# A change to a kernel

A Trainium2 kernel in raw Bass. Each change is traced through the code before it is run; then its result is given, and at the end why.

## The inputs

The reference program's inputs, by name, type and shape:

~~~text
x: float32 [6250, 128]
src: int32 [200000]
dst: int32 [200000]
edge_weight: float32 [200000]
L0_gnn_weight: float32 [3, 128, 128]
L0_gnn_w_ih: float32 [384, 128]
L0_gnn_w_hh: float32 [384, 128]
L0_gnn_b_ih: float32 [384]
L0_gnn_b_hh: float32 [384]
L1_gnn_W0: float32 [128, 128]
L1_gnn_b0: float32 [128]
L1_gnn_W1: float32 [128, 128]
L1_gnn_b1: float32 [128]
L1_gnn_W2: float32 [128, 128]
L1_gnn_b2: float32 [128]
~~~

## The kernel

This version passes the check below. Parts that the changes do not touch are left out, as marked.

~~~python
from contextlib import ExitStack
import concourse.bass as bass
from concourse import mybir
F32 = mybir.dt.float32
I32 = mybir.dt.int32
I16 = mybir.dt.int16
F16 = mybir.dt.float16
BF16 = mybir.dt.bfloat16
ALU = mybir.AluOpType
ACT = mybir.ActivationFunctionType
P = 128
N_NODES = 6250
# ... lines 13 to 28 left out
SUB = GW // 4
PARTS = GW // SUB
# ... lines 31 to 34 left out
SLAB_TILES = [(0, 13), (13, 25), (25, 37), (37, 49)]
SLABS = len(SLAB_TILES)
SHORT = SLAB_TILES[-1][1] - SLAB_TILES[-1][0]
assert all(h1 - h0 == SHORT for h0, h1 in SLAB_TILES[1:])
PIECES = 2
SH = 13
RUN_SPANS = 4
RUN = 224
RUN_BASE = N_EDGES - P * RUN
RUN_BUFS = 16
STORE = 4
STORES = RUN // STORE
STORE_TURNS = RUN_BUFS // STORE
assert STORES % STORE_TURNS == 0 and STORES * STORE == RUN
NO_SUM = P * RUN
# ... lines 50 to 55 left out
WIN = 2
# ... lines 57 to 59 left out
LANES = SPAN_PAIRS
GATHERS = NODES // WIN // LANES
WINDOWS = GATHERS * LANES
FOREIGN = P
LEAP = 336
REACH = 416
LEAPS = -(-N_EDGES // LEAP)
LAST_LEAP = (N_EDGES - REACH) // LEAP
assert LAST_LEAP * LEAP + REACH == N_EDGES and REACH >= LEAP + SHARE
AHEAD_SPANS = 4
# ... lines 70 to 82 stand in the diff
UNIT = BATCH
UNIT_WINDOWS = [(0, 5), (5, 10), (10, 14)]
UNIT_BANKS = [0, 2, 5]
UNITS = len(UNIT_WINDOWS)
# ... lines 87 to 92 stand in the diff
RZ_GATES_AT, IH_GATES_AT = 1, 2
FIRST_BATCH = 1
TURNS = {12: [(0, 4), (1, 7)], 13: [(2, 4)], 14: [(3, 4), (4, 7)], 15: [(5, 4), (6, 7)], 16: [(7, 7)], 17: [(8, 7)],
         18: [(9, 7)], 19: [(10, 7)], 20: [(11, 7)], 22: [(12, 7)]}
X_KEPT_AT = 23
PAIRS = GROUPS // 2
# ... lines 99 to 109 left out
def gnn_program(nc, x, src, dst, firsts, nodes, edges, edge_weight, gnn_w, w_ih, w_hh, b_ih, b_hh,
                W0, b0, W1, b1, W2, b2, out):
    ctx = ExitStack()
    with ctx:
# ... lines 114 to 122 left out
        sum_rows = nc.dram_tensor("sum_rows", [P * RUN + 1, P], F32).ap()
# ... lines 124 to 126 left out
        def group_slab(g, s):
            h0, h1 = SLAB_TILES[s]
            rows = adj_w[0:SIZE].rearrange("(g e) -> g e", e=PARTS * P * ROW)[bass.ds(g, 1), P * PARTS * SUB * h0:P * PARTS * SUB * h1]
            return rows.rearrange("o (p e) -> (o p) e", p=P)
        def strip_pieces(g, u):
            rows = adj_w[0:SIZE].rearrange("(g e) -> g e", e=PARTS * P * ROW)[bass.ds(g, 1), :]
            first = P * PARTS * SUB * SLAB_TILES[0][1]
            return (rows[:, 0:first].rearrange("o (s p u e) -> u (o p) s e", s=1, p=P, u=PARTS)[u],
                    rows[:, first:].rearrange("o (s p u e) -> u (o p) s e", s=SLABS - 1, p=P, u=PARTS)[u])
# ... lines 136 to 154 left out
        assert 23 * P <= ROW
        wT = sb("wT", [P, 9, P])
        run_bufs = sb("run_bufs", [P, RUN_BUFS, P])
        run_edges = sb("run_edges", [P, RUN, 3])
# ... lines 159 to 194 left out
        run_from = sb("run_from", [LANES, WIN, RUN_SPANS])
        run_last = sb("run_last", [LANES, WIN, RUN_SPANS])
        run_lane = sb("run_lane", [LANES, WIN, RUN_SPANS])
        run_mask = sb("run_mask", [LANES, WIN, RUN_SPANS])
        run_ends = sb("run_ends", [LANES, 2, WIN, RUN_SPANS], I32)
# ... lines 200 to 286 left out
        s_leap = sem("s_leap")
        s_index = sem("s_index")
        s_near = [sem(f"s_near{b}") for b in range(2)]
        s_steps = sem("s_steps")
# ... lines 291 to 312 left out
        s_bmm = sem("s_bmm")
        s_bev = sem("s_bev")
# ... lines 315 to 321 left out
        s_place = sem("s_place")
        s_none = sem("s_none")
# ... lines 324 to 327 left out
        s_stored = [sem(f"s_stored{b}") for b in range(STORE_TURNS)]
        s_ends = [sem(f"s_ends{i}") for i in range(RUN_SPANS)]
        s_last = sem("s_last")
# ... lines 331 to 341 left out
        s_mark_pool = sem("s_mark_pool")
        s_mark_pe = sem("s_mark_pe")
# ... lines 344 to 346 left out
        N_IN = 15
        N_CONST = 19
        AHEAD = 2
        KEY_STEPS = 6
        INDEX_STEPS = 3
# ... lines 352 to 361 stand in the diff
        START = 1
        FREE = 2
        SC = 8
        SC_FIRST = 11
        STAT = 2 * PT + 2
# ... lines 367 to 371 left out
        EARLY = len([j for j, (c, n) in enumerate(CHUNKS) if (c + n) * P <= DENSE * GW])
        MASK_STEPS = 5
        PLACE_STEPS = 10 + WIN * RUN_SPANS
# ... lines 375 to 393 left out
        widths = [ROWS * LANES, 2 * (2 + WPARTS) * LANES, 4 * SLOTS, 2 * 3 * SLOTS, 2 * REACH // 2, BUFS * BATCH * P // 2,
                  BUFS * BATCH * KINDS * WIDE // 2, FUSED_TILES * SPAN]
        starts_at = [sum(widths[:i]) for i in range(len(widths) + 1)]
        assert starts_at[-1] <= NODES + 6 * GW
# ... lines 398 to 400 left out
        columns = columns.bitcast(BF16).rearrange("p (b n k w t) -> p b n k w t", b=2, n=BATCHES, k=2 + WPARTS, t=2)
        edges_now = edges_now[0:LANES, :].rearrange("p (b e k) -> p b e k", b=2, k=3)
        near = near[0:LANES, :].bitcast(I16).rearrange("p (b e) -> p b e", b=2)
        hot_lo = hot_lo.bitcast(BF16).rearrange("p (b w x) -> p b w x", b=BUFS, w=BATCH)
        hot = hot.bitcast(BF16).rearrange("p (b k w x) -> p b k w x", b=BUFS, w=BATCH, k=KINDS)
        run_low = late[:, 0:RUN]
        run_nodes = run_bufs[:, 0:2, :].rearrange("p b f -> p (b f)")[:, 0:RUN]
# ... lines 408 to 410 left out
        def end_buf(span, d, part):
            return 2 * (WIN * span + d) + part
        assert end_buf(RUN_SPANS, 0, 0) <= RUN_BUFS and starts_at[-1] + P // 2 <= NODES + 6 * GW
        def sums_kept(b):
            return sum_rows[0:P * RUN, :].rearrange("(p e) f -> p e f", e=RUN)[:, STORE * b:STORE * (b + 1), :]
        def sums_made(b):
            return run_bufs[:, b % STORE_TURNS * STORE:(b % STORE_TURNS + 1) * STORE, :]
        def stored_by(turn, q):
            by_sp = [len(range(q, STORES, STORE_TURNS)), len(range(q, STORES - LAST_STORES, STORE_TURNS))]
            return 16 * sum(by_sp[min(t, 1)] for t in range(turn))
# ... lines 421 to 426 left out
        def hot_before(t, k=0):
            return BATCHES * sum(map(hot_steps, range(t))) + k * hot_steps(t)
        def evicted(t, k=0):
            return UNITS * (EV + BATCHES * sum(map(evictions, range(t))) + k * evictions(t))
        def column_steps(t):
            return COL_STEPS if has_weights(t) else 2
        def columns_before(t):
            return sum(map(column_steps, range(t)))
        def gates_at(t):
# ... lines 436 to 445 stand in the diff
            v = columns[:, par, k, kind, :, :].rearrange("p w (o t) -> p w o t", o=1)
            return v.to_broadcast([P, BATCH, width // 2, 2])
        def every_window(iota, width):
            return iota[:, :].rearrange("p (o x t) -> p o x t", o=1, t=2).to_broadcast([P, BATCH, width // 2, 2])
        def stage(i, dt=F32):
# ... lines 451 to 474 left out
        def res_tile(t, n=1):
            return shared[:, bass.ds(t * P, n * P)]
        def group(t, g):
            return t[:, bass.ds(g * GW, GW)]
# ... lines 479 to 482 left out
        def _(sp):
# ... lines 484 to 492 left out
            sp.dma_start(sum_rows[NO_SUM:NO_SUM + 1, 0:P - 1], zeros).then_inc(s_none, 16)
            sp.dma_start(sum_rows[NO_SUM:NO_SUM + 1, P - 1:P], zeros[:, 0:1]).then_inc(s_none, 16)
            sp.wait_ge(s_wsrc, 2 * 16 * WIN)
            sp.wait_ge(s_pad, 1)
            sp.dma_start(run_edges[:, :, :].rearrange("p e k -> p (e k)").bitcast(I32),
                         edges[RUN_BASE:N_EDGES, :].rearrange("(p e) k -> p (e k)", e=RUN)).then_inc(s_list, 16)
            sp.dma_start(Y[:, 0:FULL, :], x[0:FULL * P, :].rearrange("(t p) f -> p t f", p=P)).then_inc(s_xin, 16)
            sp.dma_start(Y[0:TAIL, FULL, :], x[FULL * P:N_NODES, :]).then_inc(s_xin, 16)
            def layer_streams(adj, first, layers):
                with sp.Fori(0, layers) as l:
                    with sp.Fori(0, GROUPS) as g:
                        n = (first + l) * GROUPS + g
                        for s, (h0, h1) in enumerate(SLAB_TILES):
                            sp.wait_ge(s_used, SLABS * n + s + 1)
                            sp.dma_start(slab(s).rearrange("p u h c -> p u (h c)"),
                                         strips(adj)[:, bass.ds(PARTS * g, PARTS), h0 * SUB:h1 * SUB])\
                              .then_inc(s_slab[s], 16)
            def dense_slab(layer, g, s):
                sp.wait_ge(s_used, SLABS * (layer * DENSE + g) + s + 1)
                sp.dma_start(slab(s).rearrange("p u h c -> p (u h c)"), group_slab(g, s)).then_inc(s_slab[s], 16)
            def store_sums(turn, b):
                sp.wait_ge(s_acc, RUN * turn + STORE * (b + 1))
                sp.dma_start(sums_kept(b), sums_made(b)).then_inc(s_stored[b % STORE_TURNS], 16)
            def sums_due(slab_used):
                return [b for b in range(STORES - LAST_STORES) if max(PACE_FIRST + PACE_SLABS * STORE * (b + 1) // PACE, 0) == slab_used]
            def dense_streams(layer, first=0):
                for g in range(first, DENSE):
                    for s in range(SLABS):
                        dense_slab(layer, g, s)
                        if g or layer:
                            for b in sums_due(SLABS * (g - 1 if g else DENSE - 1) + s):
                                store_sums(1 + (layer if g else layer - 1), b)
# ... lines 525 to 528 left out
            def store_strips(t):
                span = ORDER[t]
                group, par = divmod(span, 2)
                for b in range(STRIPS_PER_GATHER):
                    done = BATCHES * t + STRIP_BATCHES * (b + 1)
                    for n in range(done - STRIP_BATCHES, done):
                        for i in rounds_at(n - STORE_LAG):
                            if i % STORE == STORE - 1:
                                store_sums(0, i // STORE)
                    sp.wait_ge(s_bev, evicted(t, STRIP_BATCHES * (b + 1)))
                    sp.dma_start(strip_rows(adj_h)[STRIPS_PER_GATHER * span + b:STRIPS_PER_GATHER * span + b + 1, :, :]
                                 .rearrange("o p e -> (o p) e"),
                                 strip_h[:, b, :, :].rearrange("p h c -> p (h c)")).then_inc(s_sh[b], 16)
                    if has_weights(t):
                        column = strip_w[:, 1 - par, b, :, :]
                        first, later = strip_pieces(group, STRIPS_PER_GATHER * par + b)
                        sp.dma_start(first, column[:, 0:SH, :].rearrange("p (s h) c -> p s (h c)", s=1))\
# ... lines 546 to 550 left out
            def spans_done():
# ... lines 552 to 555 left out
                sp.wait_ge(s_bmm, UNITS * (BUFS + BATCHES * GATHERS))
# ... lines 557 to 566 left out
            with sp.If(fits):
# ... lines 568 to 582 left out
                def stream_counts(l, i, r, s):
                    h0, h1 = HALF_TILES[s]
                    sp.wait_ge(s_used_h, HALVES * (GROUPS * l + 2 * i + r) + s + 1)
                    sp.dma_start(counts_slab(r, s)[:, :, 0:h1 - h0, :].rearrange("p u h c -> p u (h c)"),
                                 strips(adj_h)[:, bass.ds(2 * PARTS * i + PARTS * r, PARTS), h0 * SUB:h1 * SUB])\
# ... lines 588 to 594 left out
                for use, (s, r) in enumerate((s, r) for s in range(HALVES) for r in range(2)):
# ... lines 596 to 610 left out
                for c, (k0, k1) in enumerate(OUT_CHUNKS):
# ... lines 612 to 617 left out
            with sp.Else():
# ... lines 619 to 626 left out
                with sp.Fori(0, BLOCKS) as b:
                    block_edges = bass.ds(b * EB, EB)
                    sp.wait_ge(s_bv, START + BV * b)
                    cols = [(src_c, src), (dst_c, dst)]
                    for k, (t, a) in enumerate(cols):
                        sp.dma_start(t[:, :], a[block_edges].rearrange("(p o) -> p o", o=1)).then_inc(s_ld[k], 16)
                    for k, (t, a) in enumerate(((src_r, src), (dst_r, dst), (w_r, edge_weight))):
# ... lines 634 to 640 left out
                for j, (c, n) in enumerate(CHUNKS):
# ... lines 642 to 649 left out
        def _(pool):
            pool.iota(bases[:, :, 0:RUN_SPANS], pattern=[[1, WIN], [SPAN, RUN_SPANS]], base=FIRST_RUN * SPAN,
# ... lines 652 to 674 left out
            pool.iota(bases[:, :, RUN_SPANS:GATHERS], pattern=[[1, WIN], [SPAN, FIRST_RUN]], base=0,
# ... lines 676 to 678 left out
            pool.iota(own_i[:, :, 0:RUN_SPANS], pattern=[[1, WIN], [SPAN, RUN_SPANS]], base=FIRST_RUN * SPAN,
                      channel_multiplier=WIN).then_inc(s_const, 1)
            pool.iota(own_i[:, :, RUN_SPANS:GATHERS], pattern=[[1, WIN], [SPAN, FIRST_RUN]], base=0,
                      channel_multiplier=WIN).then_inc(s_const, 1)
            pool.iota(lane_firsts, pattern=[[RUN, P - 1]], base=RUN, channel_multiplier=0,
# ... lines 684 to 686 left out
            def add_own(t, par):
                pool.tensor_copy(stage(weights_now), weights_of(par)).then_inc(s_own, 1)
                for to, own in ((key_now, own_key), (lo_now, own_lo)):
                    slots = stage(to).rearrange("p (d e) -> p d e", e=SHARE)[:, :, OWN:SHARE]
                    pool.tensor_copy(slots, own[:, :, bass.ds(t, 1)]).then_inc(s_own, 1)
            def near_rows(g, buf, fetch=False):
                made = [0]
                def index_step(ins):
                    made[0] += 1
                    ins.then_inc(s_index, 1)
                    pool.wait_ge(s_index, INDEX_STEPS * g + made[0])
                    pool.sem_inc(s_mark_pool, 1)
                pool.wait_ge(s_leap, g + 1)
                pool.sem_inc(s_mark_pool, 1)
                index_step(pool.tensor_scalar(leap_f[:, :], n_leaps[:, :], -1.0, float(LAST_LEAP), ALU.add, ALU.min))
                index_step(pool.tensor_scalar(leap_i[:, buf:buf + 1], leap_f[:, :], 0.0, float(LEAP), ALU.max, ALU.mult))
                if fetch:
                    gather_near(buf)
                index_step(pool.tensor_scalar(leap_start[:, buf:buf + 1], leap_f[:, :], 0.0, float(LEAP), ALU.max, ALU.mult))
                assert made[0] == INDEX_STEPS
            def gather_near(buf):
                pool.indirect_dma_start(out=near[:, buf, :], out_offset=None,
                                        in_=nodes.rearrange("(e o) -> e o", o=1),
                                        in_offset=bass.IndirectOffsetOnAxis(ap=leap_i[:, buf:buf + 1], axis=0))\
                    .then_inc(s_near[buf], 16)
            def take_places(g, buf):
                pool.wait_ge(s_steps, WIN * (g + 1))
                pool.sem_inc(s_mark_pool, 1)
# ... lines 715 to 718 left out
                pool.tensor_scalar(take_now[:, :], steps_in[:, :], leap_start[:, buf:buf + 1], float(N_EDGES - OWN),
                                   ALU.add, ALU.min).then_inc(s_take, 1)
                pool.wait_ge(s_take, g + 1)
                pool.sem_inc(s_mark_pool, 1)
            def gather(par, d):
                pool.indirect_dma_start(out=edges_now[:, par, d * SHARE:d * SHARE + OWN, :].bitcast(I32)
# ... lines 725 to 731 stand in the diff
                    ins.then_inc(s_colv, 1)
                    pool.wait_ge(s_colv, columns_before(t) + made[0])
                    pool.sem_inc(s_mark_pool, 1)
                pool.wait_ge(s_cola, t + 1)
                pool.sem_inc(s_mark_pool, 1)
                def batches(kind):
# ... lines 738 to 743 stand in the diff
                    col_step(pool.tensor_copy(part, rest.to_broadcast([P, BATCHES, BATCH, 2])))
                    if p < WPARTS - 1:
                        col_step(pool.tensor_tensor(rest, rest, part[:, :, :, 0:1], ALU.subtract))
                assert made[0] == column_steps(t)
            for par in range(2):
                pool.memset(edges_now[:, par, :, :], 0.0).then_inc(s_zero_hot, 1)
            pool.wait_ge(s_zero_hot, 2)
            for g in range(2):
                near_rows(g, g, fetch=True)
            take_places(0, 0)
            for d in range(WIN):
                gather(0, d)
            near_rows(2, 0, fetch=True)
            pool.wait_ge(s_wsrc, 16 * WIN)
            pool.sem_inc(s_mark_pool, 1)
            take_places(1, 1)
            for d in range(WIN):
                gather(1, d)
            def fetch_round(turn, i):
                if i >= RUN_BUFS:
                    if i % STORE == 0:
                        use, q = divmod(i // STORE - STORE_TURNS, STORE_TURNS)
                        pool.wait_ge(s_stored[q], stored_by(turn, q) + 16 * (use + 1))
                    pool.wait_ge(s_acc, RUN * turn + i - RUN_BUFS + 2)
# ... lines 768 to 825 stand in the diff
            for buf in range(2):
                pool.wait_ge(s_near[buf], 16 * ((GATHERS + 4 - buf) // 2))
            def fetch_rows(layer):
                pool.wait_ge(s_rows, 2 * 16 * (layer + 1))
                if layer:
                    pool.wait_ge(s_flipr, (GROUPS - DENSE) * layer)
                else:
                    pool.wait_ge(s_fagg, GATE_ORDER.index(GATHERS - 1) + 1)
                for i in range(RUN):
                    if i and i % PACE == 0:
                        used = PACE_FIRST + PACE_SLABS * (i // PACE)
                        pool.wait_ge(s_used, SLABS * (1 + DENSE * layer) + used)
                    fetch_round(1 + layer, i)
            pool.wait_ge(s_flag, 1)
            fits = pool.value_load(flag[0:1, 0:1], min_val=0, max_val=1)
            with pool.If(fits):
# ... lines 842 to 848 stand in the diff
                    pool.wait_ge(s_bv, START + BV * (b + 1))
                    pool.sem_inc(s_mark_pool, 1)
                    for adj, val, s in ((adj_w, w_sum, s_scw), (adj_c, count, s_scc)):
                        pool.indirect_dma_start(out=adj.rearrange("(e o) -> e o", o=1),
                                                out_offset=bass.IndirectOffsetOnAxis(ap=cell[:, 0:1], axis=0),
                                                in_=val[:, :], in_offset=None, compute_op=ALU.add).then_inc(s, 16)
                    pool.wait_ge(s_scw, 16 * (b + 1))
                    pool.wait_ge(s_scc, 16 * (b + 1))
                    pool.sem_inc(s_scattered, 1)
        @block.tensor
        def _(pe):
            pe.sem_inc(s_used, SLABS)
            pe.sem_inc(s_used_h, 2 * HALVES)
            pe.sem_inc(s_evac, FREE)
            pe.sem_inc(s_act, FREE)
            pe.sem_inc(s_gate, FREE)
            for s in (s_gv, s_rz, s_n, s_ye, s_ye1, s_bv, s_scattered, s_frz, s_fgv, s_fn, s_fev, s_fgate, s_norm0, s_norm1):
                pe.sem_inc(s, START)
            pe.sem_inc(s_bmm, UNITS * BUFS)
            pe.sem_inc(s_bev, EV * UNITS)
            for s in s_sw:
                pe.sem_inc(s, 16 * PIECES)
            for s in s_sh:
                pe.sem_inc(s, 16)
            pe.sem_inc(s_cent, AHEAD)
            pe.wait_ge(s_const, N_CONST)
            def node_major(layer, w):
                for j, (c, n) in enumerate(CHUNKS):
                    pe.wait_ge(s_ye, START + NC * layer + max(j - 1, 0))
# ... lines 878 to 884 left out
                pe.wait_ge(s_ye, START + NC * layer + NC)
                pe.sem_inc(s_mark_pe, 1)
            def node_chunks(layer, lo, hi, banks):
                for j in range(lo, hi):
                    c, n = CHUNKS[j]
                    users = [i for i in range(j) if banks[i] == banks[j]]
                    if users:
                        pe.wait_ge(s_ye, START + NC * (layer - 1) + users[-1] + 1)
                    if layer == 1:
                        spans = range(c * P // SPAN, ((c + n) * P - 1) // SPAN + 1)
                        pe.wait_ge(s_fgv, START + GV * (max(map(GATE_ORDER.index, spans)) + 1))
# ... lines 896 to 912 left out
            def gates(n, par, g):
                xg = xT[:, bass.ds(g * GW, GW)]
                pe.wait_ge(s_evac, FREE + n + 1)
                pe.wait_ge(s_rz, START + 2 * n)
                pe.wait_ge(s_gv, START + GV * (n - 1) + 2 if isinstance(n, int) else START + GV * n)
# ... lines 918 to 922 left out
            def gru_layers(first, layers):
                with pe.Fori(0, layers) as l:
# ... lines 925 to 928 left out
                    pe.sem_inc(s_mark_pe, 1)
# ... lines 930 to 959 left out
            def flip_runs(layer, group):
                bank = group - DENSE
                spans = range(2 * bank, 2 * bank + 2)
                pe.wait_ge(s_joined, RUN_SPANS * (layer + 1) + spans[-1] + 1)
                pe.wait_ge(s_evac, GROUPS * layer + group - WIN + FREE + 1)
                for d in range(WIN):
                    for span in spans:
                        c = (WIN * d + span - spans[0]) * LANES
                        mm = pe.matmul(ps[:, bank, c:c + LANES], run_bufs[0:LANES, end_buf(span, d, 0), :],
# ... lines 969 to 993 left out
            def last_gru_layer():
                n0 = GROUPS
                first = EARLY
                gates(GROUPS - 1, 1, GROUPS - 1)
                node_chunks(2, 4, first, THIRD_BANKS)
                aggregate(n0, 0, slabs=range(1, 2), chunks_of=2, skipped=SKIPPED)
                node_chunks(2, first, NC, THIRD_BANKS)
# ... lines 1001 to 1043 left out
            def first_messages(lo, hi):
                for c in range(lo, hi):
                    p, part = divmod(c, 2)
# ... lines 1047 to 1078 left out
            def halves_of_group(l, i, par, parts, fresh=False):
                for s in parts:
                    h0, h1 = HALF_TILES[s]
                    pe.wait_ge(s_slab_h[HALVES * par + s], 16 * (PAIRS * l + i + 1))
                    for h in range(h0, h1):
                        if fresh and l == 0:
                            p, k = divmod(h, PT)
# ... lines 1086 to 1090 left out
                        for part in (Y_high, Y_low):
                            mm = pe.matmul(ps[:, par, 0:GW], part[:, h, :], counts_slab(par, s)[:, :, h - h0, :],
                                           start=(h == 0 and part is Y_high), stop=(h == TILES - 1 and part is Y_low))
# ... lines 1094 to 1137 left out
            def slots_to_partitions(t, n_gates=None):
# ... lines 1139 to 1141 left out
                for kind, v in enumerate((key_now, lo_now, weights_now)):
# ... lines 1143 to 1145 left out
            def build_unit(buf, a, weighted):
                w0, w1 = UNIT_WINDOWS[a]
                for w in range(w0, w1):
                    for part in range(WPARTS if weighted else 1):
                        for d in range(WIN):
# ... lines 1151 to 1155 left out
                            elif part == 0:
                                rhs = hot[slots, buf, 0:2, w, 0:TILES]
                            else:
                                rhs = hot[slots, buf, 1 + part, w, 0:TILES]
                                sums = sums[:, 1, :]
                            mm = pe.matmul(sums, hot_lo[slots, buf, w, :], rhs, start=(part == 0),
                                           stop=(not weighted or part == WPARTS - 1))
                mm.then_inc(s_bmm, 1)
            def add_tiles(strip, lo, hi):
                for h in range(lo, hi):
                    mm = pe.matmul(ps[:, AGG_BANK, 0:SPAN], Y[:, h, :],
                                   strip_w[:, bass.ds(strip, 1), :, h, :].rearrange("p o b c -> p (o b) c"),
# ... lines 1168 to 1170 left out
            def flip_run(r):
                n = GATE_ORDER.index(FIRST_RUN + r)
                pe.wait_ge(s_joined, r + 1)
                pe.wait_ge(s_fev, START + n)
                for d in range(WIN):
                    at = d * LANES
                    mm = pe.matmul(ps[:, RUN_BANK, at:at + LANES], run_bufs[0:LANES, end_buf(r, d, 0), :],
                                   ident[0:LANES, 0:LANES], start=True, stop=True)
                mm.then_inc(s_fagg, 1)
            def state_of(n):
                span = GATE_ORDER[n] if isinstance(n, int) else n
                return xT[:, bass.ds(span * SPAN, SPAN)]
# ... lines 1183 to 1210 left out
            def build_counts(t):
                pe.wait_ge(s_cola, t + 1)
                for k in range(BATCHES):
                    n = BATCHES * t + k
                    if k == TRANSPOSE_AT:
                        turned = [j for m, some in TURNS.items() for j, bank in some if m < n and bank == COLUMN_BANK]
                        if turned:
                            pe.wait_ge(s_xt, turned[-1] + 1)
                        slots_to_partitions(t + 1)
# ... lines 1220 to 1228 stand in the diff
                hot0 = hot_before(RUN_SPANS) + HOT * BATCHES * w
                ev0 = evicted(RUN_SPANS) + EV * UNITS * BATCHES * w
                pe.wait_ge(s_cola, t + 1)
                for k in range(BATCHES):
                    if k == TRANSPOSE_AT:
                        slots_to_partitions(t + 1, n_gates)
# ... lines 1235 to 1240 left out
                    for a in range(UNITS):
                        if isinstance(w, int) and w == 0 and k == 0:
                            pe.wait_ge(s_bev, ev0 - UNITS + a + 1)
                        else:
                            pe.wait_ge(s_bev, ev0 + EV * (UNITS * k - UNITS + a + 1))
                        build_unit(k % BUFS, a, True)
                    if added is not None:
                        if k == FIRST_BATCH:
                            pe.wait_ge(s_fev, START + added)
                            pe.wait_ge(s_bev, ev0)
                        if k >= FIRST_BATCH:
                            lo, hi = (TILES * (k + e - FIRST_BATCH) // (BATCHES - FIRST_BATCH) for e in range(2))
# ... lines 1253 to 1258 left out
            pe.wait_ge(s_wt, 2)
            for l, bank in enumerate((3, 5, 6)):
                pe.matmul(ps[:, bank, 0:3 * P], gw_turned[:, l, :], ih_turned, start=True, stop=True).then_inc(s_mp, 1)
            slots_to_partitions(0)
            pe.wait_ge(s_wt, 5)
# ... lines 1264 to 1271 stand in the diff
            with pe.Fori(0, FIRST_RUN // 2 - 1) as i:
                with pe.Fori(0, 2) as slot:
                    w = 2 * i + slot + 2
                    build_span(w, slot, 2 * i + slot + 1, 2 * i + slot)
            pe.wait_ge(s_fev, START + FIRST_RUN - 1)
            pe.wait_ge(s_bev, evicted(GATHERS))
            pe.wait_ge(s_cola, GATHERS + 1)
            for c, n in enumerate(range(FIRST_RUN - 2, GATHERS)):
# ... lines 1280 to 1287 left out
                if c < RUN_SPANS:
# ... lines 1289 to 1295 left out
            with pe.Else():
# ... lines 1297 to 1302 left out
                with pe.Fori(0, N_LAYERS) as l:
# ... lines 1304 to 1307 left out
                    with pe.Fori(0, GROUPS // 2) as i:
                        for par in range(2):
                            n = n0 + 2 * i + par
                            aggregate(n, par, last=False)
                            pe.matmul(ps[:, par, 0:GW], wcur[:, :], in_units(xT[:, bass.ds((2 * i + par) * GW, GW)]),
                                      start=False, stop=True).then_inc(s_agg, 1)
                layer_norm(1)
                for j, (c, n) in enumerate(CHUNKS):
# ... lines 1316 to 1322 left out
        def _(act):
# ... lines 1324 to 1327 left out
            for k, b in enumerate((b0, b1, b2)):
# ... lines 1329 to 1335 left out
            def evac_runs(layer, group):
                bank = group - DENSE
                act.wait_ge(s_flipr, 2 * layer + bank + 1)
                act.wait_ge(s_gate, GROUPS * layer + group + 1)
                act.activation(aggS[bank].rearrange("p (w d) -> p d w", d=WIN),
                               ps[:, bank, 0:GW].rearrange("p (d w) -> p d w", d=WIN), ACT.Copy).then_inc(s_evac, 1)
            def keep_rows(layer, j0, j1):
                t0, t1 = j0 * CHUNK, min(j1 * CHUNK, TILES)
                act.wait_ge(s_ye, START + NC * layer + j1)
# ... lines 1345 to 1356 left out
            def take_matrix(l):
                act.dma_start(wT[:, 0:3, :].rearrange("p (o c) f -> p o (c f)", o=1),
                              m_keep[bass.ds(l, 1)].rearrange("l p f -> p l f")).then_inc(s_mat, 16)
            def take_chunks(layer, lo, hi, banks):
                for j in range(lo, hi):
                    c, n = CHUNKS[j]
                    act.wait_ge(s_yp, NC * (layer - 1) + j + 1)
                    act.activation(Y[:, c:c + n, :], ps[:, banks[j], 0:n * P].rearrange("p (c f) -> p c f", f=P), ACT.Copy)\
                       .then_inc(s_ye, 1)
            def gru_layers(first, layers):
# ... lines 1367 to 1390 left out
            def keep_norm(p, banks):
                act.wait_ge(s_stat0, STAT * (p + 1))
                for bank, (k0, k1) in zip(banks, PAIR_CHUNKS):
                    for k in range(k0, k1):
                        act.activation(res_tile(PT * p + k), ps[:, bank, (k - k0) * P:(k - k0 + 1) * P], ACT.Identity,
                                       bias=shifts[:, k:k + 1], scale=scales[:, bass.ds(PT * p + k, 1)]).then_inc(s_norm0, 1)
            def first_highs(lo, hi):
                for c in range(lo, hi):
                    p, part = divmod(c, 2)
                    act.wait_ge(s_yp1, c + 1)
                    act.wait_ge(s_stat0, STAT * (p + 1))
                    k0, k1 = PAIR_CHUNKS[part]
# ... lines 1403 to 1433 left out
            def last_gru_layer():
                n0 = GROUPS
                first = EARLY
# ... lines 1437 to 1554 left out
            def evac_span(t):
                n_gates = gates_at(t)
                dense, par = ORDER[t], ORDER[t] % 2
                for k in range(BATCHES):
# ... lines 1559 to 1575 left out
                    b, part = divmod(k, STRIP_BATCHES)
# ... lines 1577 to 1581 left out
                    for a in range(UNITS):
                        act.wait_ge(s_bmm, UNITS * (BUFS + n) + a + 1)
                        c0, (w0, w1) = part * UNIT * WIN, UNIT_WINDOWS[a]
                        for kind, strip in enumerate(kept):
                            act.activation(strip[:, :, c0:c0 + UNIT * WIN].rearrange("p h (d j) -> p d h j", d=WIN)[:, :, :, w0:w1],
                                           psum_unit(a)[:, :, kind, :, :].rearrange("p d j h -> p d h j"), ACT.Copy)\
                               .then_inc(s_bev, 1)
# ... lines 1589 to 1648 left out
        def _(dve):
            dve.memset(Y[:, FULL, :], 0.0).then_inc(s_pad, 1)
            def take_node_major(layer):
                for j, (c, n) in enumerate(CHUNKS):
                    dve.wait_ge(s_yp, NC * layer + j + 1)
# ... lines 1654 to 1676 left out
            def mark_runs():
# ... lines 1678 to 1681 left out
                dve.tensor_tensor(ends[:, 1:RUN], run_nodes[:, 1:RUN], run_nodes[:, 0:RUN - 1], ALU.is_equal).then_inc(s_mask, 1)
            def point_runs():
                sources = run_edges[:, :, 0].bitcast(I32)
                dve.wait_ge(s_acc, RUN)
# ... lines 1686 to 1691 left out
            def place_ends():
                made = [0]
                def place_step(ins):
                    made[0] += 1
                    ins.then_inc(s_place, 1)
                    dve.wait_ge(s_place, made[0])
# ... lines 1698 to 1701 left out
                dve.wait_ge(s_start, RUN_SPANS)
# ... lines 1703 to 1721 left out
            def sum_row(turn, i):
# ... lines 1723 to 1725 left out
                dve.wait_ge(s_prod, done - turn)
# ... lines 1727 to 1732 left out
            def add_rows(layer, slot, part=range(SLOT_NEXT)):
                first = rounds_by(slot)
                for i in range(first + part.start, min(first + part.stop, rounds_by(slot + 1))):
                    row = run_bufs[:, i % RUN_BUFS, :]
                    dve.wait_ge(s_row[i % RUN_BUFS], 16 * (RUN // RUN_BUFS * (1 + layer) + i // RUN_BUFS + 1))
# ... lines 1738 to 1740 left out
            def join_ends(turn, spans):
                for span in spans:
                    dve.wait_ge(s_ends[span], 16 * 2 * WIN * (turn + 1))
                    first = end_buf(span, 0, 0)
                    both = run_bufs[0:LANES, first:first + 2 * WIN, :].rearrange("p (d h) f -> p h d f", h=2)
                    dve.tensor_tensor(both[:, 0], both[:, 0], both[:, 1], ALU.add).then_inc(s_joined, 1)
# ... lines 1747 to 1793 left out
            def statistics(p, banks):
                dve.wait_ge(s_flip0, p + 1)
                dve.wait_ge(s_norm0, START + PT * p)
                dve.sem_inc(s_mark_dve, 1)
# ... lines 1798 to 1801 left out
                dve.sem_inc(s_mark_dve, 1)
# ... lines 1803 to 1805 left out
                dve.reciprocal(scales[:, bass.ds(PT * p, PT)], deviations[:, :]).then_inc(s_stat0, 1)
                dve.wait_ge(s_stat0, STAT * p + 2 * PT + 1)
                dve.scalar_tensor_tensor(out=shifts[:, :], in0=moments[:, :, 0:1].rearrange("p k o -> p (k o)"), scalar=-1.0,
                                         in1=scales[:, bass.ds(PT * p, PT)], op0=ALU.mult, op1=ALU.mult).then_inc(s_stat0, 1)
# ... lines 1810 to 1816 left out
            def first_lows(lo, hi):
                for c in range(lo, hi):
                    p, part = divmod(c, 2)
                    k0, k1 = PAIR_CHUNKS[part]
# ... lines 1821 to 1826 left out
            def last_gru_layer():
# ... lines 1828 to 1848 left out
                join_ends(2, range(RUN_SPANS))
# ... lines 1850 to 1861 left out
            def finish(p, c):
# ... lines 1863 to 1869 left out
                dve.sem_inc(s_mark_dve, 1)
# ... lines 1871 to 1873 left out
                dve.sem_inc(s_mark_dve, 1)
# ... lines 1875 to 1881 left out
            def count_layers():
                for l in range(N_LAYERS):
                    if l:
# ... lines 1885 to 1890 left out
                        for j, (c, n) in enumerate(CHUNKS):
# ... lines 1892 to 1896 left out
                    if l < N_LAYERS - 1:
                        with dve.Fori(0, GROUPS) as g:
                            dve.wait_ge(s_act, FREE + l * GROUPS + g + 1)
                            dve.sem_inc(s_mark, 1)
                            dve.tensor_reduce(x_tops[:, bass.ds(g, 1)], group(xT, g), mybir.AxisListType.X, ALU.max)\
# ... lines 1902 to 1907 left out
                dve.wait_ge(s_stat1, STAT1 * PAIRS)
                for k in range(LAST_ACT, PT):
                    t = PT * (PAIRS - 1) + k
                    dve.tensor_scalar(res_tile(t), res_tile(t), scales[:, k:k + 1], shifts[:, k:k + 1], ALU.mult, ALU.add)\
                       .then_inc(s_norm1, 1)
# ... lines 1913 to 1930 stand in the diff
                    dve.tensor_scalar(counted[:, 0:REACH], near[:, buf, :], bases[:, d, bass.ds(g, 1)], 0.0, ALU.is_lt,
                                      ALU.add, accum_out=steps_in[:, d:d + 1]).then_inc(s_steps, 1)
            def make_keys(t, par):
                made = [OWN_TILES]
                def key_step(ins):
# ... lines 1936 to 1941 left out
                for d in range(WIN):
                    key_step(dve.tensor_scalar(by_share(stage(hits))[:, d, 0:OWN], nodes_of(par, d), bases[:, d, bass.ds(t, 1)],
                                               0.0, ALU.is_equal, ALU.add, accum_out=found[:, d, bass.ds(t, 1)]))
# ... lines 1945 to 1950 left out
                assert made[0] == OWN_TILES + KEY_STEPS
# ... lines 1952 to 1956 left out
            def first_columns():
# ... lines 1958 to 1965 left out
                for kind in range(2):
                    col_step(dve.tensor_copy(columns[:, 0, :, kind, :, :], batches(kind).to_broadcast([P, BATCHES, BATCH, 2])))
                rest = batches(2)
                for p in range(WPARTS if has_weights(0) else 0):
                    part = columns[:, 0, :, 2 + p, :, :]
                    col_step(dve.tensor_copy(part, rest.to_broadcast([P, BATCHES, BATCH, 2])))
                    if p < WPARTS - 1:
                        col_step(dve.tensor_tensor(rest, rest, part[:, :, :, 0:1], ALU.subtract))
                assert made[0] == column_steps(0)
# ... lines 1975 to 1995 left out
            def hot_span(t):
                par, n_gates = t % 2, gates_at(t)
                dve.wait_ge(s_colv, columns_before(t + 1))
                for k in range(BATCHES):
                    if k == KEYS_AT:
                        dve.wait_ge(s_colp, t + 1)
                        make_keys(t + 1, 1 - par)
                    if k == STEPS_AT:
                        count_steps(t + 2, par, t // 2 + 1)
                    if k == LEAPS_AT:
# ... lines 2006 to 2010 left out
                    n = BATCHES * t + k
                    buf = k % BUFS
                    dve.wait_ge(s_bmm, UNITS * (n + 1))
# ... lines 2014 to 2023 left out
                    sum_batch(n - SUM_LAG)
# ... lines 2025 to 2041 left out
            hot_span(0)
            hot_span(1)
            mark_runs()
            dve.wait_ge(s_wtp, 1)
            dve.tensor_tensor(brz[:, :], bih[:, 0:2], bhh[:, 0:2], ALU.add).then_inc(s_brz, 1)
# ... lines 2047 to 2056 stand in the diff
            dve.wait_ge(s_start, RUN_SPANS)
            dve.tensor_scalar(run_mask[:, :, :], run_from[:, :, :], 0.0, 0.0, ALU.is_ge, ALU.add,
                              accum_out=covered[:, 1:2]).then_inc(s_found, 1)
            dve.wait_ge(s_cov, 1)
            dve.tensor_scalar(flag[:, :], ps[0:1, COVER_BANK, 0:1], float(N_EDGES + RUN_SPANS * SPAN), None, ALU.is_equal).then_inc(s_flag, 1)
            for n in range(FIRST_RUN - 2, GATHERS):
# ... lines 2063 to 2067 left out
            with dve.If(fits):
                point_runs()
                add_rows(0, -1)
                for g in range(GROUPS):
                    if g == DENSE - 1:
                        join_ends(1, range(RUN_SPANS))
# ... lines 2074 to 2078 left out
            with dve.Else():
# ... lines 2080 to 2084 left out
                with dve.Fori(0, BLOCKS) as b:
# ... lines 2086 to 2094 left out
                    strip, major, minor, col, rep, keep, m1, m2, turn = (scal[:, i:i + 1] for i in range(9))
# ... lines 2096 to 2112 left out
                    step(dve.tensor_scalar(tjunk, thresholds[:, :], m1, 0.0, ALU.is_le, ALU.add,
                                           accum_out=turn))
                    step(dve.scalar_tensor_tensor(out=turn, in0=turn, scalar=float(-WIN * UNIT), in1=col,
                                                  op0=ALU.mult, op1=ALU.add))
                    step(dve.scalar_tensor_tensor(out=col, in0=turn, scalar=-0.5, in1=col,
# ... lines 2118 to 2130 left out
                    dve.sem_inc(s_mark_dve, 1)
                    step(dve.tensor_tensor(cell[:, :], part_i[:, 0:1], part_i[:, 1:2], ALU.add))
                    assert done[0] == BV
# ... lines 2134 to 2136 left out
                with dve.Fori(0, N_LAYERS) as l:
                    dve.wait_ge(s_evac, FREE + (N_LAYERS + l) * GROUPS)
                    dve.tensor_copy(wcur[:, :], wT[:, bass.ds(6 + l, 1), :].rearrange("p o f -> p (o f)")).then_inc(s_cur, 1)
                    dve.tensor_copy(bcur[:, :], bg[:, bass.ds(l, 1)]).then_inc(s_cur, 1)
# ... lines 2141 to 2146 left out
def kernel(**inputs):
# ... lines 2148 to 2155 left out
    inputs["edges"] = _np.stack([_np.asarray(inputs["src"]), weight_bits, _np.asarray(inputs["dst"])], axis=1)
# ... lines 2157 to 2165 left out
~~~

## The check

Each version is built for the chip and then run in the instruction-level simulator with its race detector on. The run must end, and the outputs must be finite and agree with the reference within bounds. A version can fail by a data race, a semaphore race, a deadlock, NaN or inf, wrong values, a read of memory that it has not written, or a refusal by the build. The simulator fills memory that was never written with NaN and refuses most reads of bytes that still belong to an earlier tile.

## Change 1, to the kernel above

~~~diff
--- before.py
+++ after.py
@@ -70,13 +70,10 @@
 FIRST_RUN = GATHERS - RUN_SPANS
 ORDER = [*range(FIRST_RUN, GATHERS), *range(FIRST_RUN)]
 GATE_ORDER = [*range(FIRST_RUN - 1), *range(FIRST_RUN, GATHERS), FIRST_RUN - 1]
-RUN_SLOTS = range(RUN_SPANS + 1, GATHERS - 4)
-RUN_BATCHES, RUN_PER_BATCH = 4, 3
-assert len(RUN_SLOTS) * RUN_BATCHES * RUN_PER_BATCH >= RUN
 LAST_STORES = 2
-SCALE_LAG, SUM_LAG, STORE_LAG = 3, 5, 6
-PLACE_SLOT, ENDS_SLOT = 25, 25
-LOOP_LEAD = 164
+SCALE_LAG, SUM_LAG, STORE_LAG = 2, 4, 5
+PLACE_SLOT, ENDS_SLOT = 25, 26
+MARKS_PER_BATCH = 6
 TAIL_TILES = [0, 6, 15, 24, 33, 42, TILES]
 BATCH = 14
 BUFS = 2
@@ -87,6 +84,12 @@
 WPARTS = 3
 KINDS = 1 + WPARTS
 SPAN = WIN * LANES
+RUN_SLOTS = range(RUN_SPANS + 1, GATHERS - 3)
+BATCH_ROWS = [2, 2, 1, 1, 2, 1, 0, 2]
+MORE_AT, MORE_EVERY = 6, 5
+SLOT_ROWS = [[n + (k == MORE_AT and s % MORE_EVERY == 0) for k, n in enumerate(BATCH_ROWS)] for s in range(len(RUN_SLOTS))]
+assert sum(map(sum, SLOT_ROWS)) == RUN
+ENDS = 2 * WIN * RUN_SPANS
 STRIP_BATCHES = SUB // WIN // BATCH
 STRIPS_PER_GATHER = SPAN // SUB
 BATCHES = STRIPS_PER_GATHER * STRIP_BATCHES
@@ -352,10 +355,10 @@
         OWN_TILES = 4
         COL_STEPS = 2 * WPARTS + 1
         HOT = 3
-        KEYS_AT, STEPS_AT, LEAPS_AT = 2, 3, 5
+        KEYS_AT, STEPS_AT, LEAPS_AT = 2, 3, 0
         TRANSPOSE_AT = 5
         FETCH_AT = 3, 5
-        NEAR_AT = 7
+        NEAR_AT = 2
         OWN_STEPS = 3
         RZ_AT, MIX_AT, TANH_AT, BLEND_AT = 1, 4, 4, 6
         GATE_PARTS = 2
@@ -436,10 +439,17 @@
             return t - RUN_SPANS - 2 if t >= RUN_SPANS + 2 else None
         def rounds_at(n):
             slot, k = divmod(n, BATCHES)
-            if n < 0 or slot not in RUN_SLOTS or k >= RUN_BATCHES:
+            if slot not in RUN_SLOTS:
                 return range(0)
-            first = RUN_PER_BATCH * (RUN_BATCHES * RUN_SLOTS.index(slot) + k)
-            return range(min(first, RUN), min(first + RUN_PER_BATCH, RUN))
+            s = RUN_SLOTS.index(slot)
+            first = sum(map(sum, SLOT_ROWS[:s])) + sum(SLOT_ROWS[s][:k])
+            return range(first, first + SLOT_ROWS[s][k])
+        def ends_at(n):
+            slot, k = divmod(n, BATCHES)
+            if slot < ENDS_SLOT:
+                return range(0)
+            first = (slot - ENDS_SLOT) * sum(BATCH_ROWS) + sum(BATCH_ROWS[:k])
+            return range(min(first, ENDS), min(first + BATCH_ROWS[k], ENDS))
         def in_pairs(v):
             return v.rearrange("p w (x t) -> p w x t", t=2)
         def values(par, kind, k, width):
@@ -725,7 +735,7 @@
                                         .rearrange("p e k -> p (e k)"), out_offset=None, in_=edges,
                                         in_offset=bass.IndirectOffsetOnAxis(ap=take_now[:, d:d + 1], axis=0))\
                     .then_inc(s_wsrc, 16)
-            def make_columns(t, par):
+            def make_columns(t, par, n):
                 made = [0]
                 def col_step(ins):
                     made[0] += 1
@@ -738,6 +748,7 @@
                     return transposed[:, kind, :].rearrange("p (n w o) -> p n w o", w=BATCH, o=1)
                 for kind in range(2):
                     col_step(pool.tensor_copy(columns[:, par, :, kind, :, :], batches(kind).to_broadcast([P, BATCHES, BATCH, 2])))
+                fetch_batch(n)
                 rest = batches(2)
                 for p in range(WPARTS if has_weights(t) else 0):
                     part = columns[:, par, :, 2 + p, :, :]
@@ -768,58 +779,60 @@
                 pool.indirect_dma_start(out=run_bufs[:, i % RUN_BUFS, :], out_offset=None, in_=y_rows if turn else x,
                                         in_offset=bass.IndirectOffsetOnAxis(ap=run_edges[:, i, 0:1].bitcast(I32), axis=0))\
                     .then_inc(s_row[i % RUN_BUFS], 16)
-            def fetch_ends(turn, spans):
-                for b in range(STORES - LAST_STORES if turn else STORES, STORES):
+            def fetch_end(span, d, part):
+                pool.indirect_dma_start(out=run_bufs[0:LANES, end_buf(span, d, part), :], out_offset=None, in_=sum_rows,
+                                        in_offset=bass.IndirectOffsetOnAxis(ap=run_ends[:, part, d, span:span + 1], axis=0))\
+                    .then_inc(s_ends[span], 16)
+            def fetch_ends(turn):
+                for b in range(STORES - LAST_STORES, STORES):
                     pool.wait_ge(s_acc, RUN * turn + STORE * (b + 1))
                     pool.dma_start(sums_kept(b), sums_made(b)).then_inc(s_last, 16)
                 for q in range(STORE_TURNS):
                     pool.wait_ge(s_stored[q], stored_by(turn + 1, q))
-                if turn:
-                    pool.wait_ge(s_last, 16 * LAST_STORES * turn)
-                if not turn:
-                    pool.wait_ge(s_place, PLACE_STEPS)
-                    pool.wait_ge(s_none, 32)
-                for span in spans:
-                    for d in range(WIN):
-                        for part in range(2):
-                            pool.indirect_dma_start(out=run_bufs[0:LANES, end_buf(span, d, part), :], out_offset=None,
-                                                    in_=sum_rows, in_offset=bass.IndirectOffsetOnAxis(
-                                                        ap=run_ends[:, part, d, span:span + 1], axis=0))\
-                                .then_inc(s_ends[span], 16)
+                pool.wait_ge(s_last, 16 * LAST_STORES * turn)
+                for e in range(ENDS):
+                    fetch_end(e // (2 * WIN), e // 2 % WIN, e % 2)
+            def batch_begun(n):
+                pool.wait_ge(s_bmm, UNITS * (BUFS + n) + 1)
+                pool.sem_inc(s_mark_pool, 1)
             def fetch_batch(n):
-                for c, i in enumerate(rounds_at(n)):
-                    if c == 0:
-                        pool.wait_ge(s_bmm, UNITS * (BUFS + n))
-                        pool.sem_inc(s_mark_pool, 1)
+                if rounds_at(n) or ends_at(n):
+                    batch_begun(n)
+                for i in rounds_at(n):
                     if i == 0:
                         pool.wait_ge(s_list, 16)
                         pool.wait_ge(s_mask, 2)
                     fetch_round(0, i)
+                for e in ends_at(n):
+                    if e == 0:
+                        for q in range(STORE_TURNS):
+                            pool.wait_ge(s_stored[q], stored_by(1, q))
+                        pool.wait_ge(s_place, PLACE_STEPS)
+                        pool.wait_ge(s_none, 32)
+                    fetch_end(e // (2 * WIN), e // 2 % WIN, e % 2)
             def prepare_span(t):
                 par = t % 2
                 n = BATCHES * t
-                for k in range(2):
-                    fetch_batch(n + k)
+                fetch_batch(n)
                 pool.wait_ge(s_key, OWN_TILES + KEY_STEPS * (t + 2))
                 pool.wait_ge(s_colp, t + 1)
                 pool.sem_inc(s_mark_pool, 1)
                 add_own(t + 1, 1 - par)
+                fetch_batch(n + 1)
+                near_rows(t + 3, 1 - par)
+                batch_begun(n + NEAR_AT)
+                gather_near(1 - par)
+                fetch_batch(n + 2)
                 take_places(t + 2, par)
-                if t in (ENDS_SLOT, ENDS_SLOT + 1):
-                    first = RUN_SPANS // 2 * (t - ENDS_SLOT)
-                    fetch_ends(0, range(first, first + RUN_SPANS // 2))
-                fetch_batch(n + 2)
-                for d, k in enumerate(FETCH_AT):
-                    pool.wait_ge(s_bmm, UNITS * (BUFS + n + k))
-                    pool.sem_inc(s_mark_pool, 1)
-                    gather(par, d)
-                    if d == 0:
-                        fetch_batch(n + k)
-                make_columns(t + 1, 1 - par)
-                near_rows(t + 3, 1 - par)
-                pool.wait_ge(s_bmm, UNITS * (BUFS + n + NEAR_AT))
-                pool.sem_inc(s_mark_pool, 1)
-                gather_near(1 - par)
+                batch_begun(n + FETCH_AT[0])
+                gather(par, 0)
+                fetch_batch(n + 3)
+                fetch_batch(n + 4)
+                batch_begun(n + FETCH_AT[1])
+                gather(par, 1)
+                fetch_batch(n + 5)
+                make_columns(t + 1, 1 - par, n + 6)
+                fetch_batch(n + 7)
             for t in range(GATHERS):
                 prepare_span(t)
             pool.wait_ge(s_steps, WIN * (GATHERS + 2))
@@ -842,7 +855,7 @@
                 pool.wait_ge(s_mask, MASK_STEPS)
                 for layer in range(N_LAYERS - 1):
                     fetch_rows(layer)
-                    fetch_ends(1 + layer, range(RUN_SPANS))
+                    fetch_ends(1 + layer)
             with pool.Else():
                 pool.wait_ge(s_zero, 16 * 2 * STRIPS)
                 with pool.Fori(0, BLOCKS) as b:
@@ -1220,9 +1233,11 @@
                     if k == TRANSPOSE_AT + 1:
                         pe.wait_ge(s_cola, t + 2)
                     turn_inputs(n)
+                    for _ in range(MARKS_PER_BATCH):
+                        pe.sem_inc(s_mark_pe, 1)
                     pe.wait_ge(s_hot, hot_before(t, k + 1))
-                    pe.wait_ge(s_bev, evicted(t, k))
                     for a in range(UNITS):
+                        pe.wait_ge(s_bev, evicted(t, k) - UNITS + a + 1 if n else a + 1)
                         build_unit(k % BUFS, a, False)
             def build_span(w, strip, added, n_gates):
                 t = RUN_SPANS + w
@@ -1264,8 +1279,6 @@
             pe.wait_ge(s_me, N_LAYERS)
             for t in range(RUN_SPANS):
                 build_counts(t)
-                for _ in range(LOOP_LEAD // RUN_SPANS):
-                    pe.sem_inc(s_mark_pe, 1)
             pe.wait_ge(s_xt, NC)
             build_span(0, None, None, None)
             build_span(1, 1, 0, None)
@@ -1913,18 +1926,18 @@
             def by_share(v):
                 return v.rearrange("p (d e) -> p d e", e=SHARE)
             def count_leaps(g):
-                if not isinstance(g, int) or g:
+                if g:
                     dve.wait_ge(s_index, INDEX_STEPS * g)
                     dve.wait_ge(s_leap, g)
-                if not isinstance(g, int) or g >= 2:
-                    dve.wait_ge(s_steps, WIN * g)
+                if g >= 2:
+                    dve.wait_ge(s_steps, WIN * (g - 1) if g > 2 else WIN * g)
                 dve.tensor_scalar(counted[:, :], firsts_s[:, :], bases[:, 0, bass.ds(g, 1)], 0.0, ALU.is_lt, ALU.add,
                                   accum_out=n_leaps[:, :]).then_inc(s_leap, 1)
             def count_steps(g, buf, use):
                 dve.wait_ge(s_near[buf], 16 * (use + 1))
                 if not isinstance(g, int) or g:
                     dve.wait_ge(s_take, g)
-                dve.wait_ge(s_leap, max(g, 1) + 1 if isinstance(g, int) else g + 1)
+                dve.wait_ge(s_leap, g + 2)
                 for d in range(WIN):
                     if not isinstance(g, int) or g or d:
                         dve.wait_ge(s_steps, WIN * g + d)
@@ -2047,10 +2060,8 @@
             for t in range(2, GATHERS):
                 if t == PLACE_SLOT:
                     place_ends()
-                if t == ENDS_SLOT + 1:
-                    join_ends(0, range(RUN_SPANS // 2))
                 hot_span(t)
-            join_ends(0, range(RUN_SPANS // 2, RUN_SPANS))
+            join_ends(0, range(RUN_SPANS))
             dve.wait_ge(s_key, OWN_TILES + KEY_STEPS * (GATHERS + 1))
             dve.wait_ge(s_steps, WIN * (GATHERS + 2))
             dve.tensor_reduce(covered[:, 0:1], found[:, :, real], mybir.AxisListType.XY, ALU.add).then_inc(s_found, 1)
~~~

### Trace

1. Hunks in order.
 - Constants: `RUN_SLOTS` moves, lags become 2, 4, 5, `ENDS_SLOT` becomes 26, `MARKS_PER_BATCH` is new.
 - `BATCH_ROWS`, `SLOT_ROWS` and `ENDS` are new.
 - `LEAPS_AT` goes 5 to 0, `NEAR_AT` 7 to 2.
 - `rounds_at` is rewritten and `ends_at` added.
 - `make_columns` calls `fetch_batch(n)` between its copies.
 - Pool: `fetch_end`, `fetch_ends`, `batch_begun`, `fetch_batch` and `prepare_span` reorder the fetches (`run_bufs`, `s_ends`, `s_stored`, `s_last`, `s_bmm`, `s_near`). The `fetch_ends(1 + layer)` call loses its spans.
 - PE: `build_counts` waits on `s_bev` per unit and adds marks; the lead loop goes.
 - DVE: waits change in `count_leaps` (`s_steps`) and `count_steps` (`s_leap`); `join_ends(0, ...)` becomes one call at the end.

2. Sizes. `sum(BATCH_ROWS)` = 2+2+1+1+2+1+0+2 = 11. With S slots the assert needs 11·S + ceil(S/5) = 224, so S = 20 (220 + 4). `RUN_SLOTS = range(5, GATHERS - 3)` then gives GATHERS = 28, and 6272/2/28 gives LANES = 112. With SPAN = 224 and BATCH = 14 the batch count of 8 per span matches the eight entries of `BATCH_ROWS`. The assert holds on these numbers; GW itself is unprinted.

3. Rows by trip. Slot 5: k=0 gives rows 0-1, k=1 rows 2-3, k=6 has 0 + 1 extra since s=0, so the slot holds 12. Slot 6 starts at row 12. Slot 24 (s=19) ends at row 223 in batch 199. SP stores with lag 5, so batch 204 stores the last one, below 28·8 = 224. All 224 rows are covered without overlap.

4. Ends. `ends_at` gives batches of slot 26 ends 0-10 and slot 27 ends 11-15: `min(first + BATCH_ROWS[k], ENDS)` stops at 16. Does e=0 overwrite sums not yet stored? `pool.wait_ge(s_stored[q], stored_by(1, q))` waits for 16·14 = 224 on each of the four semaphores. That is the full count, so the stored data has landed by then. `place_ends()` runs before `hot_span(25)` on DVE and Pool waits `PLACE_STEPS`. That closes it for turn 0. For later turns `fetch_ends(turn)` keeps both the `s_last` wait and the store loop. The dropped turn-0 store loop was empty (`range(STORES, STORES)`).

5. Does the Pool order hang against PE within a span? `batch_begun(n + 5)` needs the first unit of batch 5, for which PE first runs `slots_to_partitions(t + 1)` at k == 5. Its data come from `add_own(t + 1, ...)`, which Pool issues before batch 1's rows. `make_columns` then fetches for n + 6, and PE's k == 6 wait is `s_cola, t + 2`, which does not need Pool's `s_colv` steps on the printed lines. No cycle there.

6. PE's `s_bev`: at n = 0 the wait is a+1, met by the initial `EV * UNITS`. For later n it asks `evicted(t, k) - UNITS + a + 1`, the previous batch's unit a, as ACT evicts units in order of a. That assumes one eviction per unit in spans without weights; the `evictions` and `psum_unit` bodies are not printed.

7. `count_leaps` and `count_steps`, steady state. In `hot_span(0)`, k = 0 now calls the next leap count. Which g? Near gathers total GATHERS + 3 (the two final `s_near` waits sum to that), and `near_rows(t + 3)` needs `s_leap >= t + 4`, so `hot_span(t)` counts t + 3 and leaps 0, 1, 2 precede it. `count_leaps(3)` waits `s_steps >= WIN * 2` = 4 and gives `s_leap` = 4. At k = 3 `count_steps(2)` waits `s_leap >= 4`. Satisfied. A middle trip t = 10: leap 13 waits `s_steps` 24, given by steps up to 11; steps 12 wait `s_leap` 14. Satisfied too.

8. The start, g = 0, 1, 2. The end wait `s_steps >= WIN * (GATHERS + 2)` and `count_steps(t + 2, ...)` in `hot_span` mean steps 0 and 1 are counted before `hot_span(0)`'s k = 3. Those calls are in lines left out, so does the verdict depend on their order? The waits:
 - `count_steps(0)`: `s_leap >= 2`, given by leaps 0 and 1.
 - `count_steps(1)`: `dve.wait_ge(s_leap, g + 2)`, now 3; it was `max(1, 1) + 1` = 2.
 - `count_leaps(2)`: `WIN * (g - 1) if g > 2 else WIN * g`, so `s_steps >= 4`, unchanged.

9. Follow the counts. `s_leap` goes up by one per `count_leaps`, confirmed by `near_rows` waiting g + 1 and `count_leaps` waiting g, so its third increment is leap 2's. `s_steps` goes up by one per d, so steps 0 give 2, and 4 needs both increments of steps 1, as `dve.wait_ge(s_steps, WIN * g + d)` and `take_places` waiting `WIN * (g + 1)` confirm. Hence steps 1 wait for leap 2 and leap 2 waits for steps 1.

10. Can any order or other source break it? Both are DVE instructions behind waits in one queue: whichever comes first blocks the other. PE's printed opening `sem_inc` list has neither `s_leap` nor `s_steps`. An offset on either would contradict the waits in step 9. The earlier version worked with steps 1 first, needing only `s_leap` 2; that route is now shut.

11. Consequence: DVE stops before the first spans. Pool stops at `near_rows(2, 0, fetch=True)`, waiting `s_leap >= 3`, so `take_places(1, 1)` and `prepare_span(0)` never begin. PE then lacks the columns and hot tiles of span 0.

12. Weighing. The row and end schedule, the store waits and the steady state of the leap counts hold on the printed lines; the PSUM side of step 6 is only partly visible. The mutual wait between `count_steps(1)` and `count_leaps(2)` comes at the start, on every schedule, before any of the moved fetches run. The forecast is a deadlock.

Verdict before the run: it deadlocks (chance of passing: 3 in 100).

### Result

The version deadlocked.

~~~text
DeadlockException: Deadlock detected!
simulate(): machine quiescent with 12 timeline(s) still parked — deadlock:
  Core 0: DVE waits for an instruction of its own.
  The program has branches, so an instruction said to be still to come may never run.
  Core 0: DVE is stuck at I-19407 (EventSemaphore, just before kernel.py:1944): s_leap (Sem164) is 2 and must be >= 3. DVE I-19414 (TensorScalarPtr, kernel.py:1934) would add 1, but comes 4 instructions after this wait, on the same engine; 28 more instructions would add to it.
  Core 0: PE is stuck at I-6473 (Matmult, kernel.py:1156): s_own (Sem171) is 0 and must be >= 3. PL I-1427 (TensorCopy, kernel.py:698) would add 1, but comes 19 instructions after I-1397, where PL is stuck; 86 more instructions would add to it.
  Core 0: PL is stuck at I-1397 (EventSemaphore, just before kernel.py:711): s_leap (Sem164) is 2 and must be >= 3. DVE I-19414 (TensorScalarPtr, kernel.py:1934) would add 1, but comes 4 instructions after I-19407, where DVE is stuck; 28 more instructions would add to it.
  Core 0: SP is stuck at I-63 (EventSemaphore, just before kernel.py:507): s_wsrc (Sem170) is 32 and must be >= 64. PL I-1420 (DMACopy, kernel.py:734) would add 16, but come
~~~

## Trying a fix

Steps 8 to 10 found it: DVE's wait before line 1944 is `count_steps(1)`, demanding `s_leap` 3 while it is 2; the increment at line 1934, 4 instructions later, is `count_leaps(2)`. Pool at line 711 needs the same count. Steps 0 and 1 must need only 2.

~~~diff
--- before.py
+++ after.py
@@ -1938,5 +1938,5 @@
                 if not isinstance(g, int) or g:
                     dve.wait_ge(s_take, g)
-                dve.wait_ge(s_leap, g + 2)
+                dve.wait_ge(s_leap, g + 2 if g > 1 else 2)
                 for d in range(WIN):
                     if not isinstance(g, int) or g or d:
~~~

Steps 1 can now run after leaps 0 and 1 and give `s_steps` 4, which releases leap 2 and then Pool. From `count_steps(2)` on the wait stays `g + 2`, matching the moved leap counts. The patch brings no new count. The remaining risk is a second fault hidden behind the early stop, in the rearranged Pool fetches, the row and end schedule or the per-unit `s_bev` waits; on the printed lines these look sound. Chance of passing: 68 in 100.

The patched version passed the check.

The run confirms that the start-up now gets past leap 2 and the check finds no second fault in the rearranged fetches, ends and `s_bev` waits; no hunk was tested alone, and the patched version was not run on a chip. The patch cures the fault. It gives up no overlap and no part of the change, since from g = 2 the wait is still `g + 2`. The printed lines show no second place to mend.

## Why change 1 failed

The deciding rule, that an in-order engine cannot pass a wait whose only missing increment lies behind it in its own queue, follows from the code and the message. Before the change, `max(g, 1) + 1` protected the start, since it asked for no leap that itself waits for steps 1. The Trainium skill's page on debugging hangs names unsatisfiable semaphore waits as a cause of hangs, so a chip would hang too (not run).

The trace in hindsight. The forecast of a deadlock was right, and steps 8 to 10 decided it. The start-up calls are left out, but step 10 showed that either order blocks; the message settles it as steps 1 first. The total of 31 leaps agrees with the message: 2 done, I-19414, 28 more.

Step 11 is looser than the message: PE is parked at a Matmult on `s_own` 0 of 3, before any hot tile matters. Step 6 rested on the unprinted `evictions`; the patched version keeps those waits and passes in the simulator.

To carry over. When a counting wait in a software-pipelined sequence is shifted to fit the steady state, evaluate it for each start-up index too, and check that the increment it newly asks for does not itself wait on the instruction being held.
